# A change to a kernel

A Trainium2 kernel in raw Bass. Each change is traced through the code before it is run; then its result is given, and at the end why.

## The inputs

From the reference program:

~~~python
kernel_name = 'mk_prb_d2_jaxref_r8_4ac153'
~~~

The reference program's inputs, by name, type and shape:

~~~text
L0_attn_x: float32 [4, 512, 128]
L0_attn_w_qkv: float32 [128, 384]
L0_attn_w_out: float32 [128, 128]
L0_attn_b_out: float32 [128]
L0_ffn_ln1_g: float32 [128]
L0_ffn_ln1_b: float32 [128]
L0_ffn_ln2_g: float32 [128]
L0_ffn_ln2_b: float32 [128]
L0_ffn_Wq: float32 [128, 128]
L0_ffn_bq: float32 [128]
L0_ffn_Wk: float32 [128, 128]
L0_ffn_bk: float32 [128]
L0_ffn_Wv: float32 [128, 128]
L0_ffn_bv: float32 [128]
L0_ffn_Wo: float32 [128, 128]
L0_ffn_bo: float32 [128]
L0_ffn_Wr: float32 [128, 8]
L0_ffn_br: float32 [8]
L0_ffn_e_w1: float32 [8, 128, 512]
L0_ffn_e_b1: float32 [8, 512]
L0_ffn_e_w2: float32 [8, 512, 128]
L0_ffn_e_b2: float32 [8, 128]
L1_attn_W_query: float32 [16, 128, 8]
L1_attn_W_key: float32 [16, 128, 8]
L1_attn_W_val: float32 [16, 128, 8]
L1_attn_W_out: float32 [16, 8, 128]
L1_ffn_router_w: float32 [128, 8]
L1_ffn_w_in: float32 [8, 128, 128]
L1_ffn_b_in: float32 [8, 128]
L1_ffn_w_out: float32 [8, 128, 128]
L1_ffn_b_out: float32 [8, 128]
~~~

## The kernel

This version passes the check below. Parts that the changes do not touch are left out, as marked.

~~~python
from contextlib import ExitStack
import concourse.bass as bass
from concourse import mybir
F32 = mybir.dt.float32
BF16 = mybir.dt.bfloat16
ALU = mybir.AluOpType
ACT = mybir.ActivationFunctionType
AX_X = mybir.AxisListType.X
P = 128
TILES = 4
HEADS, HD = 16, 8
QUADS, QH = 4, 4
# ... lines 13 to 23 stand in the diff
COL_G1, COL_B1, COL_G2, COL_B2, COL_BQ, COL_BK, COL_EB1 = range(7)
COL_BIN = COL_EB1 + 4 * EXPERTS
# ... lines 26 to 33 stand in the diff
        while n < len(extra) and done * len(extra) >= total * (n + 0.5):
            out += [extra[n]] if extra[n] else []
# ... lines 36 to 39 left out
def now(*steps):
    return [(step, False) for step in steps]
def ahead(*steps):
# ... lines 43 to 48 stand in the diff
    def heads(u, g, of=now):
        return of(("heads_turn", u, g))
# ... lines 51 to 68 stand in the diff
    def due():
        out = [step for entry in turns for step in entry[0]]
# ... lines 71 to 73 left out
    def window(u, g, of, lag=2, early=(), extra=(), before=(), late=()):
        steps = []
        for j in range(TILES):
            for k in range(len(score_pairs(u, j))):
                steps += of(("scores", u, g, j, k))
                if k == 0:
                    while len(waiting) >= lag:
                        steps += waiting.pop(0)
                    if j == 0:
                        steps += before
                    if j == lag:
                        steps += early
            waiting.append(of(("values", u, g, j)))
        return spread(steps, list(extra)) + list(late)
# ... lines 88 to 92 left out
    first = ahead(("load",), ("load_weights",), ("clear_v", 0), ("stats", "x"), ("norm", "x"), ("turn", "x"),
# ... lines 94 to 97 left out
    first += ahead(("load_experts",)) + take(6)
    first += window(0, 0, ahead, extra=take(13) + ahead(("clear_v", 1), ("project", 1, 2), ("bias", 0), ("bias", 1)))
# ... lines 100 to 106 stand in the diff
              for step in maxima(u, g, of)]
# ... lines 108 to 111 left out
    p += window(1, 1, now, before=take(1), early=heads(1, 0),
                extra=ahead(("second", 0, 0)) + take(1) + ahead(("second", 0, 1), ("project", 0, 2), ("parts", 0))
# ... lines 114 to 141 left out
    p += window(0, 3, ahead, early=heads(0, 2, ahead),
                extra=now(("second", 2, 0), ("second", 2, 1), ("route", 1), ("parts", 2), *stack(2, 0),
# ... lines 144 to 153 left out
    p += take(2) + outs[0] + take(1) + outs[1]
    p += window(2, 0, now, lag=1, extra=take(7) + outs[2] + take(6) + outs[3] + take(6))
# ... lines 156 to 163 stand in the diff
        if b == batch - 1:
            assert all(is_ahead for step, is_ahead in p if (step[0], b + is_ahead, *step[1:]) not in whole)
# ... lines 166 to 178 stand in the diff
        self.step, self.n = step, 0
    def count(self):
        self.n += self.step
        return self.n
class Order:
    def __init__(self, plan):
# ... lines 185 to 194 stand in the diff
        self.act, self.pool = {}, {}
# ... lines 196 to 222 stand in the diff
                    self.slot[step[:-1]], self.slot_before[step[:-1]] = free_slots.pop(0)
            if kind in ("values", "expert_out"):
# ... lines 225 to 232 left out
            if kind == "scores" and CAUSAL[step[2]] and step[5] == len(score_pairs(*step[2:5:2])) - 1:
                self.cut[step] = len(self.cut) + 1
# ... lines 235 to 248 stand in the diff
            if kind in ("norm", "bias"):
# ... lines 250 to 253 left out
def build(nc, x, proj, w_expert_in, w_expert_out, w_in, w_out, routers, cols, row, expert_bias, out):
    BATCH = x.shape[0]
    order = Order(plan(BATCH))
    ctx = ExitStack()
    with ctx:
        def sb(name, shape, dt=F32):
            return ctx.enter_context(nc.sbuf_tensor(name, shape, dt))
        def signal(name, step=1):
            return Signal(nc, ctx, name, step)
# ... lines 263 to 269 left out
        rows = sb("rows", [P, N_ROW])
# ... lines 271 to 277 stand in the diff
        xn = sb("xn", [P, TILES, P])
        hn = sb("hn", [P, TILES, P])
        x_bias = sb("x_bias", [P, TILES, P])
        a_sum = sb("a_sum", [P, TILES, P])
# ... lines 282 to 289 stand in the diff
        probs = sb("probs", [P, PROB_SLOTS, QH, TILES * P])
        head_sums = sb("head_sums", [P, 2, TILES * P])
# ... lines 292 to 301 stand in the diff
        rstd = sb("rstd", [P, TILES])
# ... lines 303 to 308 left out
        gate_t = sb("gate_t", [P, TILES])
# ... lines 310 to 322 stand in the diff
        pair_full = signal("pair_full")
        values_done = signal("values_done")
        vector_done = signal("vector_done")
        probs_ready = signal("probs_ready")
# ... lines 327 to 347 stand in the diff
                    u = step[2]
# ... lines 349 to 352 left out
                elif kind == "stats":
                    what = step[2]
# ... lines 355 to 418 left out
                        eng.wait_ge(scalar_done.sem, order.act["second", *order.projects[p - 1], k])
# ... lines 420 to 430 left out
                elif kind == "project":
                    u = step[2]
                    if b > 0:
                        eng.wait_ge(values_done.sem, order.done["values", b - 1, u, QUADS - 1, TILES - 1])
# ... lines 435 to 443 left out
                    else:
                        for t in range(TILES):
                            eng.tensor_copy(v_ones[u][:, t, :, 0:HD], v[:, t]).then_inc(vector_done.sem, 1)
# ... lines 447 to 449 left out
                elif kind == "parts":
                    u = step[2]
                    for k in range(2):
                        eng.wait_ge(scalar_done.sem, order.act["second", b, u, k])
                        eng.tensor_tensor(part[u][:, k, 2, :], rest[:, k, :], part[u][:, k, 1, :],
                                          ALU.subtract).then_inc(vector_done.sem, 1)
                        order.dve["part3", b, u, k] = vector_done.count()
                    eng.wait_ge(vector_done.sem, vector_done.n)
# ... lines 458 to 488 stand in the diff
                    n = vector_done.count()
                    order.work_freed[step] = n
                    order.dve[step] = n
                elif kind == "heads_turn":
# ... lines 493 to 499 left out
                    eng.tensor_tensor(dst, src[:, :, :, 0:HD], inv, ALU.mult).then_inc(vector_done.sem, 1)
# ... lines 501 to 514 left out
                        eng.wait_ge(vector_done.sem, order.dve["expert_out", b, 1, 1, 3])
# ... lines 516 to 608 left out
                elif kind == "route_turn":
                    eng.tensor_copy(gateT[:, :], bank(step)[0:EXPERTS, :]).then_inc(vector_done.sem, 1)
# ... lines 611 to 613 left out
                elif kind == "route_bias":
                    eng.wait_ge(vector_done.sem, vector_done.n)
                    flat = acc[:, :, :].rearrange("p t c -> p (t c)")
                    eng.tensor_tensor(flat, bank(step), flat, ALU.add).then_inc(vector_done.sem, 1)
# ... lines 618 to 620 left out
                elif kind == "expert_out":
                    layer, e, k = step[2:]
                    if layer == 0 and k == 0:
# ... lines 624 to 630 stand in the diff
                            out=acc[:, t, :], in0=src[:, t * P:(t + 1) * P],
# ... lines 632 to 637 left out
        def _(eng):
            for step in order.plan:
                kind, b = step[:2]
                if kind == "second":
                    u, k = step[2:]
                    eng.wait_ge(vector_done.sem, order.dve["project", b, u, k])
                    eng.activation(part[u][:, k, 1, :], rest[:, k, :], ACT.Copy).then_inc(scalar_done.sem, 1)
# ... lines 645 to 662 stand in the diff
                    u, g, j = step[2:]
                    eng.wait_ge(values_done.sem, order.done[step])
                    q = order.head_quads.index((b, u, g))
                    if q >= 2:
                        eng.wait_ge(work_full.sem, order.work["heads_turn", *order.head_quads[q - 2]] + 1)
# ... lines 668 to 674 left out
                elif kind == "expert_in":
                    layer, e, k = step[2:]
# ... lines 677 to 679 left out
                        eng.wait_ge(values_done.sem, order.done[reader])
# ... lines 681 to 708 stand in the diff
                        ins = eng.transpose(dst[:, t * P:(t + 1) * P], src[:, t, :], ident[:, :])
                    ins.then_inc(work_full.sem, 1)
                    work_full.count()
                elif kind == "project":
# ... lines 713 to 716 left out
                    eng.wait_ge(vector_done.sem, order.dve["turn", b, ("x", "h", "y")[u]])
                    dst = bank(step)
                    if k < 2:
                        ins = eng.matmul(dst, projs[:, u, k, :], src[:, :], start=True, stop=True)
                    else:
                        for t in range(TILES):
                            ins = eng.matmul(dst[:, t * P:(t + 1) * P], src[:, t * P:(t + 1) * P],
                                             projs[:, u, 2, :], start=True, stop=True)
                    ins.then_inc(work_full.sem, 1)
                    work_full.count()
                elif kind == "max":
# ... lines 728 to 753 stand in the diff
                    u, g, j, k = step[2:]
                    slot = order.stacks[b, u, g // 2]
# ... lines 756 to 769 stand in the diff
                    u, g, j = step[2:]
                    if j == 0 and order.sum_before[step]:
                        eng.wait_ge(scalar_done.sem, order.act["values", *order.sum_before[step], TILES - 1])
                    if j == 0:
                        eng.wait_ge(vector_done.sem, order.dve["project", b, u, 2])
# ... lines 775 to 777 left out
                    else:
                        eng.wait_ge(probs_ready.sem, order.pair[last_pair] + 1)
# ... lines 780 to 789 left out
                    eng.wait_ge(scalar_done.sem, order.act["values", b, u, g, TILES - 1])
# ... lines 791 to 798 left out
                    eng.wait_ge(vector_done.sem, order.dve["heads_turn", b, step[2], QUADS - 1])
# ... lines 800 to 805 left out
                    eng.wait_ge(vector_done.sem, order.dve["heads_back", b, step[2]])
# ... lines 807 to 815 left out
                    eng.wait_ge(vector_done.sem, order.dve["turn", b, "a" if layer == 0 else "y"])
# ... lines 817 to 829 left out
                elif kind == "route_bias":
                    eng.wait_ge(vector_done.sem, order.dve["route_turn", b, step[2]])
# ... lines 832 to 835 left out
                    ins.then_inc(work_full.sem, 1)
                    work_full.count()
                elif kind == "expert_in":
                    layer, e, k = step[2:]
# ... lines 840 to 842 left out
                    for f in range(2):
                        w = win[:, 4 * e + 2 * k + f, :] if layer else ew1[:, e, 2 * k + f, :]
                        ins = eng.matmul(dst[:, f, :], w, (xT if layer else hT)[:, :], start=True, stop=True)
                    ins.then_inc(pair_full.sem, 1)
                    assert pair_full.count() == order.pair[step] + 1
                elif kind == "expert_out":
# ... lines 849 to 855 stand in the diff
                        for f in chunks:
                            w = wout[:, 4 * e + k, :] if layer else ew2[:, e, f, :]
                            ins = eng.matmul(dst[:, t * P:(t + 1) * P], middle[:, f, t * P:(t + 1) * P], w,
                                             start=f == chunks[0], stop=f == chunks[-1])
                    ins.then_inc(values_done.sem, 1)
# ... lines 861 to 890 stand in the diff
                       .then_inc(gpsimd_done.sem, 1)
                    assert gpsimd_done.count() == order.pool[step]
                elif kind == "scores" and step in order.cut:
                    u, g, j, k = step[2:]
                    eng.wait_ge(probs_ready.sem, order.pair[step] + 1)
                    diagonal = probs[:, order.slot[step[:-1]], :, j * P:(j + 1) * P]
                    eng.affine_select(out=diagonal, in_=diagonal, compare_op=ALU.is_ge, fill=no_chance, base=0,
                                      pattern=[[0, QH], [1, P]], channel_multiplier=-1).then_inc(cut.sem, 1)
                    assert cut.count() == order.cut[step]
                elif kind == "bias":
# ... lines 901 to 907 left out
                    for t in range(TILES):
                        eng.tensor_tensor(dst[:, t, :], src[:, t, :], rows[:, row0:row0 + P],
                                          ALU.add).then_inc(gpsimd_done.sem, 1)
# ... lines 911 to 934 stand in the diff
                kind, b = step[:2]
                if kind == "load":
                    if b > 0:
                        eng.wait_ge(vector_done.sem, order.dve["norm", b - 1, "x"])
                        eng.wait_ge(gpsimd_done.sem, order.pool["bias", b - 1, 0])
# ... lines 940 to 947 left out
                elif kind == "load_experts":
                    for dst, src in ((ew1[:, :, :, :], w_expert_in), (ew2[:, :, :, :], w_expert_out),
# ... lines 950 to 987 stand in the diff
                    eng.wait_ge(vector_done.sem, order.dve["out_project", b, 2])
# ... lines 989 to 991 left out
def kernel(**inputs):
# ... lines 993 to 995 left out
# ... lines 996 to 1002 stand in the diff
    proj = np.stack([
# ... lines 1004 to 1030 left out
~~~

## The check

Each version is built for the chip and then run in the instruction-level simulator with its race detector on. The run must end, and the outputs must be finite and agree with the reference within bounds. A version can fail by a data race, a semaphore race, a deadlock, NaN or inf, wrong values, a read of memory that it has not written, or a refusal by the build. The simulator fills memory that was never written with NaN and refuses most reads of bytes that still belong to an earlier tile.

## Change 1, to the kernel above

~~~diff
--- before.py
+++ after.py
@@ -13,11 +13,13 @@
 EXPERTS = 8
 EPS = 1e-5
 SCALE = float(HD) ** -0.5
-WORK_BANKS = 3
+BANKS, ODD_BANK = 7, 6
 PROB_SLOTS, STACK_SLOTS = 3, 3
 CLEAR_ORDER = (1, 2, 0)
 PARTS = 3
-MAX_ROW = 96
+HALF = 64
+PRODUCTS = ((0, 0), (0, 1), (1, 0), (0, 2), (1, 1), (2, 0))
+MAX_BLOCK, ZERO_BLOCK, BLOCKS = 6, 7, 8
 SUM_COL = 8
 MASKED = -1e30
 CAUSAL = (True, True, False)
@@ -26,8 +28,10 @@
 N_COLS = COL_BIN + EXPERTS
 ROW_BOUT, ROW_BO, ROW_BV, ROW_BR = 0, P, 2 * P, 3 * P
 N_ROW = 3 * P + EXPERTS
-COST = {"max": 3, "expert_in": 17, "expert_out": 17, "scores": 5, "values": 9, "project": 9, "turn": 5,
-        "heads_turn": 4, "heads_back": 4, "out_project": 9, "route": 2, "route_turn": 4, "route_bias": 9}
+COST = {"max": 3, "expert_in": 17, "expert_out": 17, "scores": 3, "values": 9, "project": 9, "turn": 5,
+        "heads_turn": 4, "heads_back": 4, "out_project": 9, "route": 2, "route_turn": 4, "route_bias": 9,
+        "max_turn": 2}
+HELD = {"max": 15, "scores": 15, "expert_in": 18, "expert_out": 35, None: 12}
 def spread(main, extra):
     out, done, total, n = [], 0, sum(COST.get(step[0][0], 0) for step in main), 0
     for step in main:
@@ -43,6 +47,8 @@
     return [(step, True) for step in steps]
 def maxima(u, g, of=now):
     return of(*(("max", u, g, i, k) for i in range(TILES) for k in range(len(max_chunks(u, i)))))
+def share(u, i):
+    return 1 if CAUSAL[u] and i == 0 else 2
 def plan(batch):
     def turn(u, g, of=now):
         return of(("max_turn", u, g))
@@ -51,18 +57,21 @@
     def projection(u):
         return (("project", u, 0), ("project", u, 1), ("project", u, 2))
     def stack(u, half):
-        return tuple(("stack", u, half, n) for n in range(PARTS))
+        return (("stack", u, half),)
     stream = []
     turns = []
+    owed = [0]
     def take(count):
         out = []
-        for _ in range(count):
+        owed[0] += count
+        while stream and owed[0] > 0:
             out.append(stream.pop(0))
+            owed[0] -= share(*out[-1][0][1:4:2])
             for entry in turns:
                 entry[1] -= 1
             (_, u, g, i, k), is_ahead = out[-1]
             if i == TILES - 1 and k == len(max_chunks(u, i)) - 1:
-                turns.append([turn(u, g, ahead if is_ahead else now), 3])
+                turns.append([turn(u, g, ahead if is_ahead else now), 2])
             while turns and turns[0][1] == 0:
                 out += turns.pop(0)[0]
         return out
@@ -100,7 +109,7 @@
     first += window(0, 1, ahead, early=heads(0, 0, ahead), extra=take(4) + ahead(*stack(1, 0), ("clear_v", 2)) + take(8))
     first += ahead(*stack(1, 1))
     first += window(0, 2, ahead, early=heads(0, 1, ahead), extra=take(11))
-    first += window(0, 3, ahead, early=heads(0, 2, ahead), extra=take(len(stream)))
+    first += window(0, 3, ahead, early=heads(0, 2, ahead), extra=take(2 * len(stream)))
     first += rest() + due() + heads(0, 3, ahead) + ahead(("heads_back", 0), ("out_project", 0))
     stream += [step for u, g, of in ([(1, g, now) for g in (2, 3)] + [(0, g, ahead) for g in range(QUADS)]
                                      + [(2, g, now) for g in range(QUADS)] + [(1, g, ahead) for g in range(2)])
@@ -156,8 +165,9 @@
     p += ahead(*stack(1, 0))
     p += window(2, 1, now, early=heads(2, 0), extra=take(15))
     p += window(2, 2, now, early=heads(2, 1) + ahead(*stack(1, 1)), extra=take(18))
-    p += window(2, 3, now, early=heads(2, 2), extra=take(len(stream)))
+    p += window(2, 3, now, early=heads(2, 2), extra=take(2 * len(stream)))
     p += rest() + due() + heads(2, 3) + now(("heads_back", 2), ("out_project", 2), ("store",))
+    assert not stream and not turns
     whole = [(step[0], 0, *step[1:]) for step, _ in first]
     for b in range(batch):
         whole += [(step[0], b + is_ahead, *step[1:]) for step, is_ahead in p if b + is_ahead < batch]
@@ -166,13 +176,10 @@
     return whole
 def score_pairs(u, j):
     width = P * (TILES - j) if CAUSAL[u] else P * TILES
-    per_bank = {P: 4, 2 * P: 2}.get(width, 1)
-    heads = min(QH, 2 * per_bank)
-    return [(list(range(c, c + heads)), width, per_bank) for c in range(0, QH, heads)]
+    return [((0, 1), width)] if width <= 2 * P else [((0,), width), ((1,), width)]
 def max_chunks(u, i):
     keys = P * (i + 1) if CAUSAL[u] else P * TILES
-    per_bank = {P: 4, 2 * P: 2}.get(keys, 1)
-    return [(list(range(c, c + per_bank)), keys) for c in range(0, QH, per_bank)]
+    return [((0, 1), keys)] if keys <= 2 * P else [((0,), keys), ((1,), keys)]
 class Signal:
     def __init__(self, nc, ctx, name, step=1):
         self.sem = ctx.enter_context(nc.semaphore(name))
@@ -185,10 +192,10 @@
         self.plan = plan
         self.place = {step: n for n, step in enumerate(plan)}
         assert len(self.place) == len(plan)
-        works = {kind: 1 for kind in ("turn", "project", "max", "max_turn", "heads_turn", "heads_back",
-                                      "out_project", "route", "route_turn", "route_bias")}
+        singles = {"turn", "project", "max_turn", "heads_turn", "heads_back", "out_project", "route", "route_turn",
+                   "route_bias"}
         self.work, self.pair = {}, {}
-        self.bank, self.bank_before = {}, {}
+        self.banks, self.banks_before = {}, {}
         self.slot, self.slot_before = {}, {}
         self.sum_before = {}
         self.done = {}
@@ -196,27 +203,35 @@
         self.dve = {}
         self.work_freed = {}
         self.stacks, self.stack_before = {}, {}
-        self.landed = {}
+        self.q_landed, self.k_landed = {}, {}
         self.cut = {}
         n_act = n_pool = n_fills = 0
-        free_slots, free_banks, last = [(n, None) for n in range(PROB_SLOTS)], [(n, None) for n in range(WORK_BANKS)], {}
+        free_slots, last = [(n, None) for n in range(PROB_SLOTS)], {}
+        turn, user, freed = 0, [None] * BANKS, [0] * BANKS
         quad_before = None
-        fills = {}
+        q_count, k_count = [0] * STACK_SLOTS, [0] * STACK_SLOTS
         self.max_quads = [step[1:] for step in plan if step[0] == "max_turn"]
         self.head_quads = [step[1:] for step in plan if step[0] == "heads_turn"]
         self.projects = [step[1:] for step in plan if step[0] == "parts"]
         self.layers = [step[1:] for step in plan if step[0] == "gate"]
         for step in plan:
             kind = step[0]
-            if kind in works:
+            if kind in singles or kind == "max":
                 self.work[step] = len(self.work)
-            if kind in works or kind == "expert_out" and (step[2] or step[4] == 0):
-                self.bank[step], self.bank_before[step] = free_banks.pop(0)
-            if kind in works or kind == "expert_out" and step[2]:
-                free_banks.append((self.bank[step], step))
-            elif kind == "expert_out" and step[4]:
-                self.bank[step] = self.bank[*step[:4], 0]
-                free_banks.append((self.bank[step], step))
+            turn += COST.get(kind, 1)
+            if kind in ("scores", "expert_in", "max"):
+                low = min((0, 2, 4), key=lambda n: (max(freed[n], freed[n + 1]), n))
+                self.banks[step] = [low, low + 1]
+            elif kind in singles or kind == "expert_out" and (step[2] or step[4] == 0):
+                self.banks[step] = [min(range(BANKS), key=lambda n: (max(0, freed[n] - turn), n != ODD_BANK,
+                                                                     -freed[n ^ 1] if n != ODD_BANK else 0))]
+            elif kind == "expert_out":
+                self.banks[step] = self.banks[*step[:4], 0]
+            if step in self.banks:
+                self.banks_before[step] = [user[n] for n in self.banks[step] if user[n] and user[n][:4] != step[:4]
+                                           or user[n] and kind != "expert_out"]
+                for n in self.banks[step]:
+                    user[n], freed[n] = step, turn + HELD.get(kind, HELD[None])
             if kind in ("scores", "expert_in"):
                 self.pair[step] = len(self.pair)
                 if step[-1] == 0:
@@ -235,14 +250,13 @@
             if kind == "scores":
                 last[self.stacks[step[1], step[2], step[3] // 2]] = step
             if kind == "stack":
-                b, u, half, n = step[1:]
-                if n == 0:
-                    self.stacks[b, u, half] = (n_fills + 1) % STACK_SLOTS
-                    n_fills += 1
-                slot = self.stacks[b, u, half]
+                b, u, half = step[1:]
+                slot = self.stacks[b, u, half] = (n_fills + 1) % STACK_SLOTS
+                n_fills += 1
                 self.stack_before[step] = last.get(slot)
-                fills[slot] = fills.get(slot, 0) + (n == PARTS - 1)
-                self.landed[step] = fills[slot]
+                q_count[slot] += len(PRODUCTS) + (self.stack_before[step] is not None)
+                k_count[slot] += len(PRODUCTS)
+                self.q_landed[step], self.k_landed[step] = q_count[slot], k_count[slot]
             if kind in ("second", "gate_exp") or kind == "values" and step[4] == TILES - 1:
                 n_act += 1
                 self.act[step] = n_act
@@ -271,7 +285,9 @@
         ebias = sb("ebias", [EXPERTS, 2, P])
         ident = sb("ident", [P, P])
         ident16 = sb("ident16", [P, P], BF16)
-        mask_qk = sb("mask_qk", [P, P], BF16)
+        pick = sb("pick", [P, 2, P], BF16)
+        above = sb("above", [P, 2, HALF], BF16)
+        one_row = sb("one_row", [P, 1], BF16)
         minus_half = sb("minus_half", [P, TILES])
         rank = sb("rank", [P, TILES, EXPERTS])
         x_in = sb("x_in", [P, TILES, P])
@@ -282,8 +298,8 @@
         acc = sb("acc", [P, TILES, P])
         xT = sb("xT", [P, TILES * P])
         hT = sb("hT", [P, TILES * P])
-        q_stack = [sb(f"q_stack{s}", [P, HEADS // 2, TILES * P], BF16) for s in range(STACK_SLOTS)]
-        k_stack = [sb(f"k_stack{s}", [P, HEADS // 2, TILES * P], BF16) for s in range(STACK_SLOTS)]
+        q_stack = [sb(f"q_stack{s}", [P, QH, TILES * P], BF16) for s in range(STACK_SLOTS)]
+        k_stack = [sb(f"k_stack{s}", [P, QH, TILES * P], BF16) for s in range(STACK_SLOTS)]
         v_ones = [sb(f"v_ones{u}", [P, TILES, HEADS, 32]) for u in range(3)]
         part = [sb(f"part{u}", [P, 2, PARTS, TILES * P], BF16) for u in range(3)]
         rest = sb("rest", [P, 2, TILES * P])
@@ -292,10 +308,10 @@
         heads = sb("heads", [P, TILES, P])
         inv_sum = sb("inv_sum", [P, TILES, QH])
         headsT = sb("headsT", [P, TILES * P])
-        neg_max = sb("neg_max", [P, 2, QH, TILES])
-        max_part = sb("max_part", [P, 2, PARTS, QH * TILES], BF16)
-        max_rest = sb("max_rest", [P, 2, QH * TILES])
-        maxT = sb("maxT", [PARTS * QH * TILES, 2, P], BF16)
+        neg_max = sb("neg_max", [P, 2, 2, 2, TILES])
+        max_part = sb("max_part", [P, 2, 2, BLOCKS, 2 * TILES], BF16)
+        max_rest = sb("max_rest", [P, 2, 2, 2 * TILES])
+        maxT = sb("maxT", [P, 2, P], BF16)
         stats = sb("stats", [P, TILES, 6])
         mean_var = sb("mean_var", [P, TILES, 2])
         var_eps = sb("var_eps", [P, TILES])
@@ -310,13 +326,16 @@
         gate = sb("gate", [P, TILES, EXPERTS])
         gateT = sb("gateT", [EXPERTS, TILES * P])
         psum = ctx.enter_context(nc.psum_tensor("psum", [P, 8, 512], F32))
-        pair_bank = [psum[:, 0:2, :], psum[:, 2:4, :]]
-        sum_bank = psum[:, 4, :]
-        work_bank = [psum[:, 5 + n, :] for n in range(WORK_BANKS)]
+        sum_bank = psum[:, BANKS, :]
+        def one_bank(step):
+            return psum[:, order.banks[step][0], :]
+        def two_banks(step):
+            low, high = order.banks[step]
+            return psum[:, low:high + 1, :]
         first_loaded = ctx.enter_context(nc.semaphore("first_loaded"))
         loaded = ctx.enter_context(nc.semaphore("loaded"))
         experts_loaded = ctx.enter_context(nc.semaphore("experts_loaded"))
-        made = ctx.enter_context(nc.semaphore("made"))
+        made = signal("made")
         x_loaded = ctx.enter_context(nc.semaphore("x_loaded"))
         stored = ctx.enter_context(nc.semaphore("stored"))
         work_full = signal("work_full")
@@ -327,21 +346,22 @@
         scalar_done = signal("scalar_done")
         gpsimd_done = signal("gpsimd_done")
         cut = signal("cut")
-        SYNC_DMAS, GPSIMD_DMAS = 12, 6
         sync_landed = [signal(f"sync_landed{slot}", 16) for slot in range(STACK_SLOTS)]
         gpsimd_landed = [signal(f"gpsimd_landed{slot}", 16) for slot in range(STACK_SLOTS)]
         max_landed = [signal("max_landed0", 16), signal("max_landed1", 16)]
         N_LOADS, N_EXPERT_LOADS = 5, 4
-        N_MADE = 6
+        N_MADE, N_CLEARED = 25, 2
         block = ctx.enter_context(nc.Block())
         @block.vector
         def _(eng):
             eng.memset(minus_half[:, :], -0.5)
             for e in range(EXPERTS):
                 eng.memset(rank[:, :, e:e + 1], float(EXPERTS - e))
+            eng.memset(max_part[:, :, :, :, :], 0.0).then_inc(vector_done.sem, 1)
+            vector_done.count()
             def bank(step):
                 eng.wait_ge(work_full.sem, order.work[step] + 1)
-                return work_bank[order.bank[step]]
+                return one_bank(step)
             for step in order.plan:
                 kind, b = step[:2]
                 if kind == "clear_v":
@@ -458,31 +478,31 @@
                 elif kind == "max":
                     u, g, i, k = step[2:]
                     q = order.max_quads.index((b, u, g))
-                    hs, keys = max_chunks(u, i)[k]
-                    src = bank(step)[:, 0:len(hs) * keys].rearrange("p (h k) -> p h k", h=len(hs))
-                    eng.tensor_reduce(neg_max[:, q % 2, hs[0]:hs[0] + len(hs), i], src, AX_X,
+                    xs, keys = max_chunks(u, i)[k]
+                    eng.wait_ge(work_full.sem, order.work[step] + 1)
+                    src = two_banks(step)[:, :, 0:len(xs) * keys].rearrange("p a (x k) -> p a x k", x=len(xs))
+                    eng.tensor_reduce(neg_max[:, q % 2, :, xs[0]:xs[-1] + 1, i], src, AX_X,
                                       ALU.max, negate=True).then_inc(vector_done.sem, 1)
                     n = vector_done.count()
                     order.work_freed[step] = n
                     if i == TILES - 1 and k == len(max_chunks(u, i)) - 1:
-                        m = neg_max[:, q % 2, :, :].rearrange("p h i -> p (h i)")
-                        parts, left = max_part[:, q % 2], max_rest[:, q % 2, :]
+                        m = neg_max[:, q % 2].rearrange("p a x i -> p a (x i)")
+                        parts, left = max_part[:, q % 2], max_rest[:, q % 2]
                         eng.wait_ge(vector_done.sem, n)
                         if q >= 2:
                             eng.wait_ge(work_full.sem, order.work["max_turn", *order.max_quads[q - 2]] + 1)
-                        eng.tensor_copy(parts[:, 0, :], m).then_inc(vector_done.sem, 1)
+                        eng.tensor_copy(parts[:, :, 0, :], m).then_inc(vector_done.sem, 1)
                         eng.wait_ge(vector_done.sem, vector_done.count())
-                        eng.tensor_tensor(left, m, parts[:, 0, :], ALU.subtract).then_inc(vector_done.sem, 1)
+                        eng.tensor_tensor(left, m, parts[:, :, 0, :], ALU.subtract).then_inc(vector_done.sem, 1)
                         eng.wait_ge(vector_done.sem, vector_done.count())
-                        eng.tensor_copy(parts[:, 1, :], left).then_inc(vector_done.sem, 1)
+                        eng.tensor_copy(parts[:, :, 1, :], left).then_inc(vector_done.sem, 1)
                         eng.wait_ge(vector_done.sem, vector_done.count())
-                        eng.tensor_tensor(parts[:, 2, :], left, parts[:, 1, :], ALU.subtract)\
+                        eng.tensor_tensor(parts[:, :, 2, :], left, parts[:, :, 1, :], ALU.subtract)\
                            .then_inc(vector_done.sem, 1)
                         order.dve["max_part", b, u, g] = vector_done.count()
                 elif kind == "max_turn":
                     q = order.max_quads.index(step[1:])
-                    rows48 = PARTS * QH * TILES
-                    src = bank(step)[0:rows48, 0:P // 2].bitcast(BF16)
+                    src = bank(step)[:, 0:P // 2].bitcast(BF16)
                     if q >= 2:
                         eng.wait_ge(max_landed[q % 2].sem, 16 * (q // 2))
                     eng.tensor_copy(maxT[:, q % 2, :], src).then_inc(vector_done.sem, 1)
@@ -624,7 +644,7 @@
                         continue
                     expert = e if layer == 0 else 4 * e + k
                     eng.wait_ge(values_done.sem, order.done[step])
-                    src = work_bank[order.bank[step]]
+                    src = one_bank(step)
                     eng.wait_ge(vector_done.sem, vector_done.n)
                     for t in range(TILES):
                         eng.scalar_tensor_tensor(
@@ -645,18 +665,17 @@
                     assert scalar_done.count() == order.act[step]
                 elif kind == "scores":
                     u, g, j, k = step[2:]
-                    hs, width, per_bank = score_pairs(u, j)[k]
+                    xs, width = score_pairs(u, j)[k]
                     n = order.pair[step]
                     reader = order.slot_before[step[:-1]]
                     if k == 0 and reader:
                         eng.wait_ge(values_done.sem, order.done[reader])
                     eng.wait_ge(pair_full.sem, n + 1)
-                    dst = probs[:, order.slot[step[:-1]], hs[0]:hs[0] + len(hs), TILES * P - width:TILES * P]
-                    if per_bank == 1:
-                        src = pair_bank[n % 2][:, :, 0:width]
-                    else:
-                        src = pair_bank[n % 2].rearrange("p a q -> p (a q)")[:, 0:len(hs) * width]
-                        src = src.rearrange("p (h q) -> p h q", h=len(hs))
+                    dst = probs[:, order.slot[step[:-1]], 2 * xs[0]:2 * xs[-1] + 2, TILES * P - width:TILES * P]
+                    src = two_banks(step)[:, :, 0:len(xs) * width]
+                    if len(xs) > 1:
+                        dst = dst.rearrange("p (x a) q -> p a x q", a=2)
+                        src = src.rearrange("p a (x q) -> p a x q", x=len(xs))
                     eng.activation(dst, src, ACT.Exp, scale=SCALE).then_inc(probs_ready.sem, 1)
                     assert probs_ready.count() == n + 1
                 elif kind == "values" and step[4] == TILES - 1:
@@ -681,28 +700,31 @@
                     eng.wait_ge(pair_full.sem, n + 1)
                     for f in range(2):
                         c = (COL_BIN if layer else COL_EB1) + 4 * e + 2 * k + f
-                        ins = eng.activation(probs[:, order.slot[step[:-1]], 2 * k + f, :], pair_bank[n % 2][:, f, :],
+                        ins = eng.activation(probs[:, order.slot[step[:-1]], 2 * k + f, :], two_banks(step)[:, f, :],
                                              ACT.Gelu_apprx_tanh if layer else ACT.Gelu, bias=col[:, c:c + 1])
                     ins.then_inc(probs_ready.sem, 1)
                     assert probs_ready.count() == n + 1
         @block.tensor
         def _(eng):
+            def bank_free(step):
+                for user in order.banks_before[step]:
+                    if user in order.pair:
+                        eng.wait_ge(probs_ready.sem, order.pair[user] + 1)
+                    else:
+                        eng.wait_ge(vector_done.sem, order.work_freed[user])
             def bank(step):
-                if order.bank_before[step]:
-                    eng.wait_ge(vector_done.sem, order.work_freed[order.bank_before[step]])
-                return work_bank[order.bank[step]]
+                bank_free(step)
+                return one_bank(step)
             def pair(step):
-                n = order.pair[step]
-                if n >= 2:
-                    eng.wait_ge(probs_ready.sem, n - 1)
-                return pair_bank[n % 2]
+                bank_free(step)
+                return two_banks(step)
             for step in order.plan:
                 kind, b = step[:2]
                 if kind == "turn":
                     what = step[2]
                     src = hn if what in ("h", "a") else xn
                     if b == 0 and what == "x":
-                        eng.wait_ge(made, N_MADE)
+                        eng.wait_ge(made.sem, N_MADE)
                     eng.wait_ge(vector_done.sem, order.dve["norm", b, what])
                     dst = bank(step)
                     for t in range(TILES):
@@ -728,26 +750,28 @@
                     u, g, i, k = step[2:]
                     slot = order.stacks[b, u, g // 2]
                     if (g % 2, i, k) == (0, 0, 0):
-                        n = 16 * order.landed["stack", b, u, g // 2, PARTS - 1]
-                        eng.wait_ge(sync_landed[slot].sem, SYNC_DMAS * n)
-                        eng.wait_ge(gpsimd_landed[slot].sem, GPSIMD_DMAS * n)
-                    hs, keys = max_chunks(u, i)[k]
-                    dst = bank(step)
-                    for c, h in enumerate(hs):
-                        head, col0 = 4 * (g % 2) + h, c * keys
-                        ins = eng.matmul(dst[:, col0:col0 + keys],
-                                         q_stack[slot][0:MAX_ROW, head, i * P:(i + 1) * P],
-                                         k_stack[slot][0:MAX_ROW, head, 0:keys], start=True, stop=not CAUSAL[u])
-                        if CAUSAL[u]:
-                            ins = eng.matmul(dst[:, col0 + keys - P:col0 + keys], ident16[:, :], mask_qk[:, :],
-                                             start=False, stop=True)
+                        fill = ("stack", b, u, g // 2)
+                        eng.wait_ge(sync_landed[slot].sem, 16 * order.q_landed[fill])
+                        eng.wait_ge(gpsimd_landed[slot].sem, 16 * order.k_landed[fill])
+                    xs, keys = max_chunks(u, i)[k]
+                    dst = pair(step)
+                    for n, x in enumerate(xs):
+                        for a in range(2):
+                            rows_of, head, col0 = slice(HALF * a, HALF * a + HALF), 2 * (g % 2) + x, n * keys
+                            ins = eng.matmul(dst[:, a, col0:col0 + keys],
+                                             q_stack[slot][rows_of, head, i * P:(i + 1) * P],
+                                             k_stack[slot][rows_of, head, 0:keys], start=True, stop=not CAUSAL[u])
+                        for upper, a in ((0, 0), (0, 1), (1, 0), (1, 1)) if CAUSAL[u] else ():
+                            rows_of, col0 = slice(HALF * a, HALF * a + HALF), (n + 1) * keys - P + HALF * upper
+                            ins = eng.matmul(dst[:, a, col0:col0 + HALF], pick[rows_of, upper, :],
+                                             above[rows_of, upper, :], start=False, stop=upper == 1)
                     ins.then_inc(work_full.sem, 1)
                     work_full.count()
                 elif kind == "max_turn":
                     q = order.max_quads.index(step[1:])
-                    dst = bank(step)[0:PARTS * QH * TILES, 0:P // 2].bitcast(BF16)
+                    dst = bank(step)[:, 0:P // 2].bitcast(BF16)
                     eng.wait_ge(vector_done.sem, order.dve["max_part", *step[1:]])
-                    eng.transpose(dst, max_part[:, q % 2].rearrange("p a b -> p (a b)"),
+                    eng.transpose(dst, max_part[:, q % 2].rearrange("p a n c -> p (a n c)"),
                                   ident16[:, :]).then_inc(work_full.sem, 1)
                     work_full.count()
                 elif kind == "scores":
@@ -756,14 +780,15 @@
                     if j == 0 and k == 0:
                         q = order.max_quads.index((b, u, g))
                         eng.wait_ge(max_landed[q % 2].sem, 16 * (q // 2 + 1))
-                    hs, width, per_bank = score_pairs(u, j)[k]
+                    xs, width = score_pairs(u, j)[k]
                     dst = pair(step)
-                    for c, h in enumerate(hs):
-                        head, col0 = 4 * (g % 2) + h, (c % per_bank) * width
-                        o = dst[:, c // per_bank, col0:col0 + width]
-                        ins = eng.matmul(o, k_stack[slot][:, head, j * P:(j + 1) * P],
-                                         q_stack[slot][:, head, TILES * P - width:TILES * P],
-                                         start=True, stop=True)
+                    for n, x in enumerate(xs):
+                        for a in range(2):
+                            rows_of, head = slice(HALF * a, HALF * a + HALF), 2 * (g % 2) + x
+                            ins = eng.matmul(dst[:, a, n * width:(n + 1) * width],
+                                             k_stack[slot][rows_of, head, j * P:(j + 1) * P],
+                                             q_stack[slot][rows_of, head, TILES * P - width:TILES * P],
+                                             start=True, stop=True)
                     ins.then_inc(pair_full.sem, 1)
                     assert pair_full.count() == order.pair[step] + 1
                 elif kind == "values":
@@ -849,7 +874,7 @@
                     layer, e, k = step[2:]
                     if k == 0:
                         eng.wait_ge(probs_ready.sem, order.pair["expert_in", b, layer, e, 1] + 1)
-                    dst = bank(step) if layer or k == 0 else work_bank[order.bank[step]]
+                    dst = bank(step)
                     middle = probs[:, order.slot["expert_in", b, layer, e]]
                     for t in range(TILES) if layer else range(2 * k, 2 * k + 2):
                         chunks = (k,) if layer else range(4)
@@ -861,30 +886,38 @@
                     assert values_done.count() == order.done[step]
         @block.gpsimd
         def _(eng):
-            for tile in (ident, ident16, mask_qk):
-                eng.memset(tile[:, :], 0.0).then_inc(made, 1)
-            eng.wait_ge(made, 3)
-            for tile in (ident, ident16):
-                eng.affine_select(out=tile[:, :], in_=tile[:, :], compare_op=ALU.not_equal, fill=1.0, base=0,
-                                  pattern=[[-1, P]], channel_multiplier=1).then_inc(made, 1)
-            eng.affine_select(out=mask_qk[:, :], in_=mask_qk[:, :], compare_op=ALU.is_ge, fill=MASKED, base=0,
-                              pattern=[[-1, P]], channel_multiplier=1).then_inc(made, 1)
+            for tile in (ident, ident16, pick, above, one_row):
+                eng.memset(tile[tuple(slice(None) for _ in tile.shape)], 0.0).then_inc(made.sem, 1)
+                made.count()
+            def select(tile, what, fill, base, step_of, across):
+                eng.wait_ge(made.sem, made.n)
+                eng.affine_select(out=tile, in_=tile, compare_op=what, fill=fill, base=base,
+                                  pattern=[[step_of, tile.shape[-1]]], channel_multiplier=across)\
+                   .then_inc(made.sem, 1)
+                made.count()
+            select(ident[:, :], ALU.not_equal, 1.0, 0, -1, 1)
+            select(ident16[:, :], ALU.not_equal, 1.0, 0, -1, 1)
+            for a in range(2):
+                rows_of = slice(HALF * a, HALF * a + HALF)
+                select(pick[rows_of, 0, 0:HALF], ALU.not_equal, 1.0, 0, -1, 1)
+                select(pick[rows_of, 1, HALF:P - 1], ALU.not_equal, 1.0, 0, -1, 1)
+                select(pick[rows_of, 1, 0:HALF], ALU.not_equal, 1.0, 1 - HALF, 0, 1)
+                select(above[rows_of, 0, :], ALU.is_ge, MASKED, 0, -1, 1)
+                select(above[rows_of, 1, :], ALU.is_ge, MASKED, 0, -1, 1)
+                select(above[rows_of, 1, :], ALU.not_equal, MASKED, 1 - HALF, 0, 1)
+                for d in range(PARTS):
+                    select(one_row[rows_of, :], ALU.not_equal, 1.0, -(BLOCKS * d + MAX_BLOCK), 0, 1)
+            assert made.n == N_MADE
+            eng.wait_ge(made.sem, N_MADE)
             no_chance = eng.to_reg(0.0)
             for step in order.plan:
                 kind, b = step[:2]
                 if kind == "clear_stack":
                     slot = step[2]
-                    n = N_MADE + 3 * CLEAR_ORDER.index(slot)
-                    eng.wait_ge(made, n)
-                    if gpsimd_done.n:
-                        eng.wait_ge(gpsimd_done.sem, gpsimd_done.n)
-                    eng.memset(q_stack[slot][64:P, :, :].bitcast(mybir.dt.uint32), 0).then_inc(made, 1)
-                    eng.wait_ge(made, n + 1)
-                    eng.memset(k_stack[slot][64:P, :, :].bitcast(mybir.dt.uint32), 0).then_inc(made, 1)
-                    eng.wait_ge(made, n + 2)
-                    eng.memset(k_stack[slot][MAX_ROW:MAX_ROW + PARTS, :, :].bitcast(mybir.dt.uint32), 0x3F803F80)\
-                       .then_inc(made, 1)
-                    eng.wait_ge(made, n + 3)
+                    eng.wait_ge(made.sem, N_MADE)
+                    eng.memset(q_stack[slot][:, :, :].bitcast(mybir.dt.uint32), 0).then_inc(made.sem, 1)
+                    eng.tensor_copy(k_stack[slot][:, :, :].rearrange("p x q -> p (x q)"),
+                                    one_row[:, :].to_broadcast([P, QH * TILES * P])).then_inc(made.sem, 1)
                 elif kind == "norm":
                     eng.wait_ge(vector_done.sem, order.dve["stats", b, step[2]])
                     eng.tensor_tensor(rstd[:, :], var_eps[:, :], minus_half[:, :], ALU.pow)\
@@ -911,24 +944,23 @@
                         n = gpsimd_done.count()
                     assert n == order.pool[step]
                 elif kind == "stack":
-                    u, half, j = step[2:]
-                    if j == PARTS - 1:
-                        continue
+                    u, half = step[2:]
                     slot, reader = order.stacks[b, u, half], order.stack_before[step]
-                    if order.landed["stack", b, u, half, PARTS - 1] == 1:
-                        eng.wait_ge(made, N_MADE + 3 * CLEAR_ORDER.index(slot) + 3)
                     if reader:
                         eng.wait_ge(pair_full.sem, order.pair[reader] + 1)
-                    if j == 0:
-                        eng.wait_ge(vector_done.sem, order.dve["project", b, u, 1])
-                    else:
-                        eng.wait_ge(scalar_done.sem, order.act["second", b, u, 1])
-                    for i in range(PARTS):
-                        r = 24 * i + 8 * j
-                        eng.dma_start(k_stack[slot][r:r + 8, :, :],
-                                      part[u][64 * half:64 * half + 64, 1, j, :])\
+                    else:
+                        eng.wait_ge(made.sem, N_MADE + N_CLEARED * (CLEAR_ORDER.index(slot) + 1))
+                    eng.wait_ge(vector_done.sem, order.dve["project", b, u, 1])
+                    for n, (_, part_of) in sorted(enumerate(PRODUCTS), key=lambda entry: entry[1][1]):
+                        if n == 1:
+                            eng.wait_ge(scalar_done.sem, order.act["second", b, u, 1])
+                        if part_of == 2:
+                            eng.wait_ge(vector_done.sem, order.dve["part3", b, u, 1])
+                        eng.dma_start(k_stack[slot][n:P:BLOCKS, :, :],
+                                      part[u][HALF * half:HALF * half + HALF, 1, part_of, :])\
                            .then_inc(gpsimd_landed[slot].sem, 16)
                         gpsimd_landed[slot].count()
+                    assert gpsimd_landed[slot].n == 16 * order.k_landed[step]
         @block.sync
         def _(eng):
             for step in order.plan:
@@ -950,38 +982,32 @@
                                      (win[:, :, :], w_in), (wout[:, :, :], w_out)):
                         eng.dma_start(dst, src).then_inc(experts_loaded, 16)
                 elif kind == "stack":
-                    u, half, i = step[2:]
+                    u, half = step[2:]
                     slot, reader = order.stacks[b, u, half], order.stack_before[step]
-                    if order.landed["stack", b, u, half, PARTS - 1] == 1:
-                        eng.wait_ge(made, N_MADE + 3 * CLEAR_ORDER.index(slot) + 3)
                     if reader:
                         eng.wait_ge(pair_full.sem, order.pair[reader] + 1)
-                    if i == 0:
-                        eng.wait_ge(vector_done.sem, order.dve["project", b, u, 0])
-                    elif i == 1:
-                        eng.wait_ge(scalar_done.sem, order.act["second", b, u, 0])
-                    else:
-                        eng.wait_ge(vector_done.sem, order.dve["part3", b, u, 0])
-                    for j in range(PARTS):
-                        r = 24 * i + 8 * j
-                        eng.dma_start(q_stack[slot][r:r + 8, :, :],
-                                      part[u][64 * half:64 * half + 64, 0, i, :])\
+                        eng.dma_start(q_stack[slot][MAX_BLOCK:P:BLOCKS, :, :], k_stack[slot][ZERO_BLOCK:P:BLOCKS, :, :])\
                            .then_inc(sync_landed[slot].sem, 16)
                         sync_landed[slot].count()
-                    if i == PARTS - 1:
-                        eng.wait_ge(vector_done.sem, order.dve["part3", b, u, 1])
-                        for n in range(PARTS):
-                            r = 24 * n + 8 * i
-                            eng.dma_start(k_stack[slot][r:r + 8, :, :],
-                                          part[u][64 * half:64 * half + 64, 1, i, :])\
-                               .then_inc(sync_landed[slot].sem, 16)
-                            sync_landed[slot].count()
+                    else:
+                        eng.wait_ge(made.sem, N_MADE + N_CLEARED * (CLEAR_ORDER.index(slot) + 1))
+                    eng.wait_ge(vector_done.sem, order.dve["project", b, u, 0])
+                    for n, (part_of, _) in enumerate(PRODUCTS):
+                        if n == 2:
+                            eng.wait_ge(scalar_done.sem, order.act["second", b, u, 0])
+                        if part_of == 2:
+                            eng.wait_ge(vector_done.sem, order.dve["part3", b, u, 0])
+                        eng.dma_start(q_stack[slot][n:P:BLOCKS, :, :],
+                                      part[u][HALF * half:HALF * half + HALF, 0, part_of, :])\
+                           .then_inc(sync_landed[slot].sem, 16)
+                        sync_landed[slot].count()
+                    assert sync_landed[slot].n == 16 * order.q_landed[step]
                 elif kind == "max_turn":
                     u, g = step[2:]
                     q = order.max_quads.index((b, u, g))
-                    slot, head0 = order.stacks[b, u, g // 2], 4 * (g % 2)
+                    slot, x0 = order.stacks[b, u, g // 2], 2 * (g % 2)
                     eng.wait_ge(vector_done.sem, order.dve[step])
-                    eng.dma_start(q_stack[slot][MAX_ROW:MAX_ROW + PARTS, head0:head0 + 4, :],
+                    eng.dma_start(q_stack[slot][MAX_BLOCK:P:BLOCKS, x0:x0 + 2, :],
                                   maxT[:, q % 2, :]).then_inc(max_landed[q % 2].sem, 16)
                     max_landed[q % 2].count()
                 elif kind == "store":
@@ -996,7 +1022,8 @@
     a = {name: np.asarray(value) for name, value in inputs.items()}
     D = a["L0_attn_x"].shape[2]
     def by_channel(w):
-        return w.reshape(*w.shape[:-1], 2, HEADS // 2, HD).swapaxes(-1, -2).reshape(w.shape)
+        heads_of = w.reshape(*w.shape[:-1], 2, QH, 2, HD)
+        return np.moveaxis(heads_of, (-2, -1, -3), (-3, -2, -1)).reshape(w.shape)
     def of_heads(w):
         return w.transpose(1, 0, 2).reshape(D, D)
     wqkv = a["L0_attn_w_qkv"]
~~~

### Trace

1. Hunks in order.
- Constants: work banks and `MAX_ROW` go; `BANKS, ODD_BANK = 7, 6`, `HALF`, `PRODUCTS`, blocks of 8, `COST["scores"]` 3, `HELD`.
- `plan`: one `stack` step per half; `take` counts shares of work; an emptiness assert.
- `score_pairs`, `max_chunks`: index pairs x, each over two banks.
- `Order`: `banks`, `banks_before` from estimated `turn`/`freed`; `q_landed`, `k_landed`.
- SBUF: `pick`, `above`, `one_row`; smaller stacks; new shapes of `neg_max`, `max_part`, `max_rest`, `maxT`.
- PSUM: `one_bank`, `two_banks` over banks 0-6, sums in bank 7; `made` becomes a Signal, `N_MADE` 25.
- Vector: memset of `max_part`; max steps in a/x layout.
- Scalar: exp and gelu read `two_banks`.
- Tensor: `bank_free`; 64-row matmuls; mask by `pick`/`above`.
- GpSimd: constants, clears, k DMAs. Sync: q DMAs, max DMA. Host: `by_channel`.

2. Channel layout. `reshape(..., 2, QH, 2, HD)` then `moveaxis` gives row 64·half + 32a + 4d + x for head 8·half + 2x + a. `q_stack[slot][n:P:BLOCKS, :, :]` names 16 partitions n + 8(8a+d), with x in the free dimension. The 64 x 512 source flows into 16 x 4 x 512 in that order. Row 64a + 8d + n then holds channel d of product n. Steps along partitions stay in dim 0, as the Trainium skill's SBUF page requires. Closes.

3. Do the products pair? Q goes by `enumerate(PRODUCTS)`: n=0,1 part 0, n=2 after the `second` wait, n=5 after `part3`. K is sorted by its part: n = 0, 2, 5, then 1, 4 after the wait at n=1, then 3 after `part3`. Each block pairs (q part, k part) as listed. Six increments match `len(PRODUCTS)`; the refill adds the zero copy to q.

4. Max rows. The transpose of `p (a n c)` has 2·8·8 = 128 columns, so `maxT` row is 64a + 8n + 4x + i. Its DMA writes `MAX_BLOCK:P:BLOCKS`, 16 x 2 x 512, with part n landing in row d = n. `one_row` becomes 1 at 6, 14 and 22 of each half, the three parts. The unused blocks n = 3..7 come from `eng.memset(max_part...)`, zero before the first transpose, because the same vector queue later signals `max_part` after its own waits. Old max rows are replaced by `k_stack[ZERO_BLOCK...]`, which no k DMA writes. The first max waits the full `q_landed`, including that copy. Closes.

5. Mask and count. Memsets 5, ident selects 2, per half 3 + 3 + 3 = 9: 5 + 2 + 18 = 25. For upper 0, `pick` is identity on queries 0..63 and `above` masks j > p. For upper 1, rows 0..62 reach queries 64..126, row 63 reaches queries 0..63 with all 64 keys masked; query 127 needs none. That is the causal mask. It assumes the select counts partitions from the operand's start; the Trainium skill does not say, though both halves using the same base are consistent with it.

6. Do two row tiles write one bank? Rows 0-63 always write `dst[:, 0]`, rows 64-127 `dst[:, 1]`, masks included. The PSUM page's row-tile hazard is avoided inside a step. A second x opens its group after the first one's masks were issued, in disjoint columns; matmuls keep program order. Closes.

7. Clears: each slot adds two increments on one queue, and the first fill waits `N_MADE + 2*(index+1)`: 27, 29, 31 for slots 1, 2, 0. Both DMA engines wait it. Whether `parts` precedes every `stack` lies partly in omitted lines; the printed instance, `("parts", 2), *stack(2, 0)`, does.

8. Bank reuse. `bank_free` waits only for `order.banks_before[step]`, formed by `user[n][:4] != step[:4] or user[n] and kind != "expert_out"`. For layer 0 it spares k=1, which adds into k=0's bank. But in layer 1 a step is ("expert_out", b, 1, e, k) with k 0..3, each allocated its own bank; `[:4]` drops k. Can a later k of the same e receive the bank of an earlier k? If so no wait is emitted.

9. Hand run for layer 1, e=0. `turn` grows by 17 before the choice, so holds of 12 or 15 from preceding steps have expired at k=0. The key `(max(0, freed-turn), n != ODD_BANK, ...)` then prefers bank 6, with freed = t + 35. At k=1 turn is t + 17: bank 6 has 18 left, another bank X is taken, freed t + 52. At k=2 turn is at least t + 34. If one max (cost 3) stands between, t + 37 is past t + 35 and bank 6 wins again. Without one, bank 6 has 1 left and k=2 goes elsewhere; k=3 at t + 51 takes bank 6. Either way the recorded user is k=0 of the same e. A `max_turn` before k=2 does not steal it, since bank 6 still counts as held when it would choose.

10. The composition of `outs` is in omitted lines. The printed `take(2) + outs[0] + take(1) + outs[1]`, followed by `outs[2]` and `outs[3]` inside window (2,0), suggests pairs of k, though that is an inference. Bank 6 being free at k=0 needs no other long hold just before.

11. Does another wait order it? On the tensor side expert_out waits `probs_ready` only at k == 0, then `dst = bank(step)`. An intervening max waits for users of its own pair of banks, which were planned before k=0, since it takes the oldest pair. k=1 waits for X's former user. Vector reads bank 6 with four `scalar_tensor_tensor` after `values_done` for k=0; nothing returns from that read to the tensor queue before k=2 or k=3 writes. The PSUM page says the hardware does not arbitrate: a TensorE write and a VectorE read in one bank and quadrant collide, giving `PSUM_COLLISION`.

12. Other reuses: for scores, max, turns and projects, `kind != "expert_out"` keeps every user, and `probs_ready` or `work_freed` covers them. Reuse between different e, or after another kind, keeps its wait too.

13. Vector shapes: `two_banks(...)` as `p a x k` reduces to [P, 2, len], matching `neg_max[:, q % 2, :, xs, i]`; exp's `p (x a) q -> p a x q` matches head 2x + a. Stacks halve in size, so space falls.

14. Weighing: layouts, masks and DMA counts hold. The fault is the filter by `step[:4]`, which drops the wait between layer-1 expert outputs of one e sharing a bank. The allocator's arithmetic leads to such sharing under the inferred order. The expected failure is the tensor engine overwriting a bank that the vector engine may still read.

Verdict before the run: it fails with a data race (chance of passing: 22 in 100).

### Result

The version passed the check.

## Why change 1 passed

A near version failed with a data race:

~~~text
RaceCondition: Serialization hazard (Pool instruction with Q7 core 4 reading SBUF partitions 64-79 then Pool instruction with Q7 core 0 reading SBUF partitions 64-79): the earlier instruction is Pool instruction #12 and engine Pool is only synchronized with Pool instructions through #9 when the current instruction issues; two Q7 cores both reading, or both writing, the same 16 SBUF partitions at the same time can corrupt data and hang the Pool engine (seen on trn2 hardware). Make the Pool engine wait for the earlier instruction's completion before it issues the current one.
Earlier instruction:
[cut]
~~~

From that version to this one (the hunks that bear on the fault; 10 others are left out):

~~~diff
--- before.py
+++ after.py
@@ -889,13 +888,14 @@
         def _(eng):
             for tile in (ident, ident16, pick, above, one_row):
-                eng.memset(tile[tuple(slice(None) for _ in tile.shape)], 0.0).then_inc(made, 1)
-            eng.wait_ge(made, 5)
-            for tile in (ident, ident16):
-                eng.affine_select(out=tile[:, :], in_=tile[:, :], compare_op=ALU.not_equal, fill=1.0, base=0,
-                                  pattern=[[-1, P]], channel_multiplier=1).then_inc(made, 1)
+                eng.memset(tile[tuple(slice(None) for _ in tile.shape)], 0.0).then_inc(made.sem, 1)
+                made.count()
             def select(tile, what, fill, base, step_of, across):
+                eng.wait_ge(made.sem, made.n)
                 eng.affine_select(out=tile, in_=tile, compare_op=what, fill=fill, base=base,
                                   pattern=[[step_of, tile.shape[-1]]], channel_multiplier=across)\
-                   .then_inc(made, 1)
+                   .then_inc(made.sem, 1)
+                made.count()
+            select(ident[:, :], ALU.not_equal, 1.0, 0, -1, 1)
+            select(ident16[:, :], ALU.not_equal, 1.0, 0, -1, 1)
             for a in range(2):
                 rows_of = slice(HALF * a, HALF * a + HALF)
@@ -905,11 +905,9 @@
                 select(above[rows_of, 0, :], ALU.is_ge, MASKED, 0, -1, 1)
                 select(above[rows_of, 1, :], ALU.is_ge, MASKED, 0, -1, 1)
-            eng.wait_ge(made, 17)
-            for a in range(2):
-                select(above[HALF * a:HALF * a + HALF, 1, :], ALU.not_equal, MASKED, 1 - HALF, 0, 1)
-            for d in range(PARTS):
-                for a in range(2):
-                    select(one_row[HALF * a:HALF * a + HALF, :], ALU.not_equal, 1.0, -(BLOCKS * d + MAX_BLOCK), 0, 1)
-                eng.wait_ge(made, 21 + 2 * d)
+                select(above[rows_of, 1, :], ALU.not_equal, MASKED, 1 - HALF, 0, 1)
+                for d in range(PARTS):
+                    select(one_row[rows_of, :], ALU.not_equal, 1.0, -(BLOCKS * d + MAX_BLOCK), 0, 1)
+            assert made.n == N_MADE
+            eng.wait_ge(made.sem, N_MADE)
             no_chance = eng.to_reg(0.0)
             for step in order.plan:
~~~

The easiest place to break was the Pool setup. `ident` and `ident16` are selected over all 128 partitions, while `pick`, `above` and `one_row` are selected per half, with `rows_of` starting at 0 or 64. Q7 cores count from the operand's start, so partitions 64-79 belong to core 4 in a full-range select and to core 0 in a second-half select.

The message states the deciding rule: two cores both reading, or both writing, the same 16 partitions must be separated by a wait for the earlier instruction's completion.

In the near version `select` had no wait, and after `eng.wait_ge(made, 5)` the next was `eng.wait_ge(made, 17)`. The full-range selects and the first five selects of each half were therefore issued unordered. The message's core 4, then core 0, both on 64-79, fits a full-range select of `ident` or `ident16` followed by a second-half select. The first second-half `pick` select is the likely later one; the message as printed does not name it.

Here `eng.wait_ge(made.sem, made.n)` inside `select` waits for every earlier counted increment before each select, and `made.count()` keeps the number true up to 25. In `clear_stack` both instructions start at partition 0, so their core maps agree. The kernel before the change waited on `made` before its selects, and all three covered all 128 partitions.

On a chip. No chip run of this version is shown, and a pass in the simulator leaves that open.

The trace in hindsight. The race that steps 9 to 11 argue for was not found. Step 8 reads the filter `user[n][:4] != step[:4]` correctly: a same-e layer-1 reuse would add no wait of its own. Its remark on layer 0 is inexact: by `range(2 * k, 2 * k + 2)`, k=1 does not add to the sums of k=0 but writes tiles 2 and 3 of the same bank. Step 9's arithmetic rests on an assumed order of the expert outputs of e=0, which stands in omitted lines.

Step 11 then says that nothing returns from the vector read to the tensor queue. It did not check the printed `eng.wait_ge(vector_done.sem, order.dve["max_part", *step[1:]])` in `max_turn`, and it set aside `bank_free` for the maxima between the expert outputs because each takes the oldest pair, which rests on the same assumed order. Either kind of wait, on a vector instruction later than the first read, also covers that read. A possible race was ranked as expected. Whether the banks were never shared, or were ordered this way, the printed lines do not settle.

No step visited Pool overlap. Step 5 counted the 25 increments correctly but not the change of core map between `ident16[:, :]` and `pick[rows_of, ...]`; the wait in `select` closes that.

To carry over. Before calling a missing bank wait a race, look for other waits on the reader's semaphore that cover it.
